# A change to a kernel

A Trainium2 kernel in Tile for eight cores. Each change is traced through the code before it is run; then its result is given, and at the end why.

## The inputs

From the reference program:

~~~python
kernel_name = 'mk_adj_resnorm_d1_adj_r2_5202cc'
~~~

The reference program's inputs, by name, type and shape, before any split over the cores:

~~~text
x: bfloat16 [128, 128, 384]
adj: bfloat16 [128, 128, 128]
L0_gnn_wq: bfloat16 [384, 384]
L0_gnn_bq: bfloat16 [384]
L0_gnn_wk: bfloat16 [384, 384]
L0_gnn_bk: bfloat16 [384]
L0_gnn_wv: bfloat16 [384, 384]
L0_gnn_bv: bfloat16 [384]
L0_gnn_wo: bfloat16 [384, 384]
L0_gnn_bo: bfloat16 [384]
L0_gnn_w1: bfloat16 [384, 1536]
L0_gnn_b1: bfloat16 [1536]
L0_gnn_w2: bfloat16 [1536, 384]
L0_gnn_b2: bfloat16 [384]
L0_gnn_alpha1: bfloat16 [384]
L0_gnn_gamma1: bfloat16 [384]
L0_gnn_alpha2: bfloat16 [384]
L0_gnn_gamma2: bfloat16 [384]
~~~

## The kernel

This version passes the check below.

~~~python
from concourse import bass, mybir
from concourse.libnrt import (
    PhysicalAddress,
    get_dma_mask_from_physical,
    logical_to_physical_core_id,
)
from concourse.masks import make_identity
BF = mybir.dt.bfloat16
F32 = mybir.dt.float32
ACTF = mybir.ActivationFunctionType
ALU = mybir.AluOpType
AX = mybir.AxisListType
ENG = mybir.EngineType
NB = 16
G = 4
NG = NB // G
NL = 2
D = 384
H = 8
DH = 48
FF = 1536
KT = 3
FT = 12
SCALE = DH**-0.5
ROOT_D = D**0.5
def input_shard_spec():
    return {}
def _phys(logical, node):
    return logical_to_physical_core_id(logical, node, trn_type="TRN2")
def kernel(tc, ins, outs):
    nc = tc.nc
    V, S, P, T = nc.vector, nc.scalar, nc.gpsimd, nc.tensor
    out = outs[0]
    w = {k[7:]: v for k, v in ins.items() if k.startswith("L0_gnn_")}
    x_in, adj_in = ins["x"], ins["adj"]
    import contextlib
    with contextlib.ExitStack() as es:
        cst = es.enter_context(tc.sbuf_pool(name="cst", bufs=1))
        big = es.enter_context(tc.sbuf_pool(name="big", bufs=2))
        wk2 = es.enter_context(tc.sbuf_pool(name="wk2", bufs=2))
        sm = es.enter_context(tc.sbuf_pool(name="sm", bufs=8))
        ps = es.enter_context(tc.psum_pool(name="ps", bufs=8))
        def bank(name="bank"):
            return ps.tile([128, 512], F32, name=name, tag="bank")
        def half(tile):
            return tile[:].bitcast(BF)
        rx = cst.tile([128, 7, NL, D], BF, name="rx")
        dpool = es.enter_context(tc.tile_pool(name="dpool", bufs=1, space=bass.MemoryType.DRAM))
        rxd = dpool.tile([7, NB - NL, 128, D], BF, name="rxd")
        res = cst.tile([128, NB, D], BF, name="res")
        x_all = cst.tile([128, NB, D], BF, name="x_all")
        adj_all = cst.tile([128, NB, 128], BF, name="adj_all")
        ident = cst.tile([128, 128], BF, name="ident")
        pid = nc.sync.partition_id()
        def load_x(lo, hi):
            nc.sync.dma_start(out=x_all[:, lo:hi, :],
                              in_=x_in[bass.ds(pid * NB + lo, hi - lo)].rearrange("b p d -> p b d"))
        def load_adj(lo, hi):
            nc.sync.dma_start(out=adj_all[:, lo:hi, :],
                              in_=adj_in[bass.ds(pid * NB + lo, hi - lo)].rearrange("b p d -> p b d"))
        def wload(name, kt, n, eng):
            t = cst.tile([128, kt, n], BF, name=name + "_sb")
            eng.dma_start(out=t[:], in_=w[name].rearrange("(k p) n -> p k n", p=128))
            return t
        vec = cst.tile([28, 128], BF, name="vec")
        V.memset(vec[:], 0.0)
        V.memset(vec[0:1, :].rearrange("o (g c) -> o g c", c=32)[:, :, :16], 1.0)
        warm = cst.tile([128, 512], BF, name="warm")
        V.memset(warm[:], 0.0)
        wqd = wload("wq", KT, D, nc.scalar)
        for i, nme in enumerate(("bq", "bk")):
            lo = 22 + 3 * i
            nc.scalar.dma_start(out=vec[lo : lo + 2, :].rearrange("t (g c) -> t g c", c=32),
                                in_=w[nme].rearrange("(t g e) -> t g e", t=2, e=DH)[:, :, :32])
            nc.scalar.dma_start(out=vec[lo + 2 : lo + 3, :].rearrange("o (g j c) -> o g j c", j=2, c=16),
                                in_=w[nme].rearrange("(o j g e) -> o g j e", o=1, j=2, e=DH)[:, :, :, 32:])
        make_identity(nc, ident[:])
        load_x(0, 2)
        load_x(2, 4)
        wkd = wload("wk", KT, D, nc.sync)
        load_adj(0, 4)
        wv = wload("wv", KT, D, nc.sync)
        nc.sync.dma_start(out=vec[19:22, :], in_=w["bv"].rearrange("(t c) -> t c", c=128))
        wo = wload("wo", KT, D, nc.sync)
        def bcast(name):
            t = cst.tile([128, D], BF, name=name + "_b")
            nc.sync.dma_start(out=t[:], in_=w[name][:].partition_broadcast(128))
            return t
        bo_b = bcast("bo")
        load_x(4, 8)
        load_adj(4, 8)
        nc.sync.dma_start(out=vec[13:16, :], in_=w["alpha1"].rearrange("(t c) -> t c", c=128))
        nc.sync.dma_start(out=vec[16:19, :], in_=w["gamma1"].rearrange("(t c) -> t c", c=128))
        nc.sync.dma_start(out=vec[1:13, :], in_=w["b1"].rearrange("(t c) -> t c", c=128))
        al1_b = bcast("alpha1")
        ga1_b = bcast("gamma1")
        b2_b = bcast("b2")
        w1 = wload("w1", KT, FF, nc.sync)
        load_x(8, 12)
        load_adj(8, 12)
        w2 = wload("w2", FT, D, nc.sync)
        al2_b = bcast("alpha2")
        ga2_b = bcast("gamma2")
        load_x(12, 16)
        load_adj(12, 16)
        mhalf = cst.tile([128, 1], F32, name="mhalf")
        V.memset(mhalf[:], -0.5)
        tick = cst.tile([128, 1], F32, name="tick")
        S.activation(tick[:], mhalf[:], ACTF.Exp)
        wps = bank()
        for _ in range(9):
            T.matmul(wps[:], warm[:, :128], warm[:], start=True, stop=True)
        wqp = cst.tile([128, KT, 3, 128], BF, name="wqp")
        wkp = cst.tile([128, KT, 3, 128], BF, name="wkp")
        def permute(wp, wd):
            src = wd[:].rearrange("p k (h e) -> p k h e", e=DH)
            V.tensor_copy(wp[:, :, 0:2, :].rearrange("p k t (g c) -> p k (t g) c", c=32), src[:, :, :, :32])
            dst = wp[:, :, 2, :].rearrange("p k (g j c) -> p k g j c", j=2, c=16)
            for j in range(2):
                V.tensor_copy(dst[:, :, :, j, :], src[:, :, 4 * j : 4 * j + 4, 32:])
        vtb = cst.tile([128, 28], BF, name="vtb")
        vt = cst.tile([128, 28], F32, name="vt")
        modd = cst.tile([128, 1], F32, name="modd")
        bqs = cst.tile([128, 3], F32, name="bqs")
        def consts_qk():
            tp = bank()
            T.transpose(half(tp)[:, :28], vec[:], ident[:28, :28])
            V.tensor_copy(vt[:, 22:28], half(tp)[:, 22:28])
            V.tensor_copy(vt[:, 0:1], half(tp)[:, 0:1])
            V.tensor_scalar(out=bqs[:], in0=vt[:, 22:25], scalar1=SCALE, scalar2=None, op0=ALU.mult)
            V.tensor_scalar(out=modd[:], in0=vt[:, 0:1], scalar1=-1.0, scalar2=1.0, op0=ALU.mult, op1=ALU.add)
        bo_c = cst.tile([128, D], F32, name="bo_c")
        b1c = cst.tile([128, FT], F32, name="b1c")
        gb_b = cst.tile([128, D], BF, name="gb_b")
        al2_f = cst.tile([128, D], F32, name="al2_f")
        def consts_late():
            tp = bank()
            T.transpose(half(tp)[:, :28], vec[:], ident[:28, :28])
            V.tensor_copy(vtb[:, 19:22], half(tp)[:, 19:22])
            p = bank()
            for k in range(KT):
                T.matmul(p[:, :D], vtb[:, 19 + k : 20 + k].to_broadcast([128, 128]), wo[:, k, :],
                         start=k == 0, stop=k == KT - 1)
            V.tensor_add(bo_c[:], p[:, :D], bo_b[:])
        def consts_ffn():
            tp = bank()
            T.transpose(half(tp)[:, :28], vec[:], ident[:28, :28])
            V.tensor_copy(vtb[:, 1:19], half(tp)[:, 1:19])
            V.tensor_copy(vt[:, 1:19], half(tp)[:, 1:19])
            p2 = bank()
            for f in range(FT):
                for k in range(KT):
                    T.matmul(p2[:, f : f + 1], w1[:, k, f * 128 : (f + 1) * 128], vtb[:, 16 + k : 17 + k],
                             start=k == 0, stop=k == KT - 1)
            V.tensor_add(b1c[:], vt[:, 1:13], p2[:, :FT])
            for k in range(KT):
                V.tensor_scalar(out=w1[:, k, :], in0=w1[:, k, :], scalar1=vt[:, 13 + k : 14 + k], scalar2=None,
                                op0=ALU.mult)
            V.tensor_scalar(out=al2_f[:], in0=al2_b[:], scalar1=ROOT_D, scalar2=None, op0=ALU.mult)
        def inv_root(dst, src, eps):
            P.tensor_scalar(out=dst[:], in0=src, scalar1=eps, scalar2=None, op0=ALU.add)
            P.tensor_tensor(out=dst[:], in0=dst[:], in1=mhalf[:], op=ALU.pow)
        st = {}
        rl_all = cst.tile([128, NB, H], F32, name="rl_all")
        et_all = cst.tile([128, NB, 128], BF, name="et_all")
        vs = []
        for i in range(8):
            v = cst.tile([128, H, DH + 1], BF, name=f"v{i}")
            P.memset(v[:, :, DH : DH + 1], 1.0)
            vs.append(v)
        def stage_ax(g, k):
            d = st.setdefault(g, {})
            if k == 0:
                d["xT"] = big.tile([128, KT, 512], BF, name="xT")
                d["qT"] = big.tile([128, 3, 512], BF, name="qT")
                d["kT"] = big.tile([128, 4, 512], BF, name="kT")
                d["x1T"] = big.tile([128, KT, 512], BF, name="x1T")
            tp = bank("ax")
            for b in range(G):
                T.transpose(half(tp)[:, b * 128 : (b + 1) * 128], x_all[:, g * G + b, k * 128 : (k + 1) * 128],
                            ident[:])
            V.tensor_copy(d["xT"][:, k, :], half(tp)[:, :512])
        def stage_aj(g):
            tp = bank("aj")
            for b in range(G):
                T.transpose(half(tp)[:, b * 128 : (b + 1) * 128], adj_all[:, g * G + b, :], ident[:])
            S.activation(et_all[:, g * G : (g + 1) * G, :].rearrange("p b k -> p (b k)"), half(tp)[:, :512], ACTF.Exp)
        def stage_aq(g, t):
            d = st[g]
            p = bank("aq")
            for k in range(KT):
                T.matmul(p[:], wqp[:, k, t, :], d["xT"][:, k, :], start=k == 0, stop=k == KT - 1)
            S.activation(d["qT"][:, t, :], p[:], ACTF.Identity, bias=bqs[:, t : t + 1], scale=SCALE)
        def stage_ak(g, t):
            d = st[g]
            p = bank("ak")
            for k in range(KT):
                T.matmul(p[:], wkp[:, k, t, :], d["xT"][:, k, :], start=k == 0, stop=k == KT - 1)
            bias = vt[:, 25 + t : 26 + t]
            if t < 2:
                V.tensor_scalar(out=d["kT"][:, t, :], in0=p[:], scalar1=bias, scalar2=None, op0=ALU.add)
            else:
                V.tensor_scalar(out=d["kT"][:, 2, :], in0=p[:], scalar1=bias, scalar2=vt[:, 0:1], op0=ALU.add,
                                op1=ALU.mult)
                V.tensor_scalar(out=d["kT"][:, 3, :], in0=p[:], scalar1=bias, scalar2=modd[:], op0=ALU.add,
                                op1=ALU.mult)
        def stage_av(g, b):
            p = bank("av")
            for k in range(KT):
                T.matmul(p[:, :D], st[g]["xT"][:, k, b * 128 : (b + 1) * 128], wv[:, k, :], start=k == 0,
                         stop=k == KT - 1)
            S.activation(vs[(g * G + b) % 8][:, :, :DH], p[:, :D].rearrange("p (h c) -> p h c", c=DH), ACTF.Copy)
        bt = {}
        def stage_b1(i0):
            d = st[i0 // G]
            sp = [bank("b1") for _ in range(4)]
            for b in range(2):
                cs = slice((i0 + b) % G * 128, ((i0 + b) % G + 1) * 128)
                for j in range(2):
                    for g in range(4):
                        r = slice(32 * g, 32 * g + 32)
                        o = sp[g][:, (b * 2 + j) * 128 : (b * 2 + j + 1) * 128]
                        T.matmul(o, d["kT"][r, j, cs], d["qT"][r, j, cs], start=True, stop=False,
                                 tile_position=(32 * g, 0))
                    for g in range(4):
                        r = slice(32 * g, 32 * g + 32)
                        o = sp[g][:, (b * 2 + j) * 128 : (b * 2 + j + 1) * 128]
                        T.matmul(o, d["kT"][r, 2 + j, cs], d["qT"][r, 2, cs], start=False, stop=True,
                                 tile_position=(32 * g, 0))
            pe = wk2.tile([128, 4, 2, 2, 128], BF, name="pe")
            for g in range(4):
                S.activation(pe[:, g].rearrange("p b j q -> p (b j q)"), sp[g][:], ACTF.Exp)
            for b in range(2):
                pr = wk2.tile([128, 4, 2, 128], BF, name="pr", bufs=4)
                bt[i0 + b] = {"pr": pr}
                V.tensor_tensor(out=pr[:], in0=pe[:, :, b],
                                in1=et_all[:, i0 + b, :].unsqueeze(1).unsqueeze(1).to_broadcast([128, 4, 2, 128]),
                                op=ALU.mult)
        def stage_b2a(i):
            e = bt[i]
            e["xb"] = xb = wk2.tile([128, D], F32, name="xb", bufs=4)
            P.tensor_tensor(out=xb[:], in0=x_all[:, i, :], in1=bo_c[:], op=ALU.add)
            cx = bank("b2a")
            v = vs[i % 8]
            for h in range(H):
                T.matmul(cx[:, h * 49 : (h + 1) * 49], e["pr"][:, h % 4, h // 4, :], v[:, h, :],
                         start=True, stop=True)
            c3 = cx[:, : H * 49].rearrange("p (h c) -> p h c", c=49)
            rl = rl_all[:, i, :]
            V.reciprocal(rl, c3[:, :, DH])
            e["cxn"] = cxn = wk2.tile([128, H, DH], BF, name="cxn")
            V.tensor_tensor(out=cxn[:], in0=c3[:, :, :DH], in1=rl.unsqueeze(2).to_broadcast([128, H, DH]), op=ALU.mult)
        def stage_b2b(i):
            e = bt[i]
            ct = bank("b2b")
            cf = e["cxn"][:].rearrange("p h c -> p (h c)")
            for k in range(KT):
                T.transpose(half(ct)[:, k * 128 : (k + 1) * 128], cf[:, k * 128 : (k + 1) * 128], ident[:])
            e["cT"] = cT = wk2.tile([128, D], BF, name="cT")
            V.tensor_copy(cT[:], half(ct)[:, :D])
        def stage_b3(i):
            e = bt[i]
            ao = bank("b3")
            for k in range(KT):
                T.matmul(ao[:, :D], e["cT"][:, k * 128 : (k + 1) * 128], wo[:, k, :], start=k == 0, stop=k == KT - 1)
            r = wk2.tile([128, D], F32, name="r")
            V.tensor_tensor(out=r[:], in0=ao[:, :D], in1=e["xb"][:], op=ALU.add)
            sq = wk2.tile([128, D], BF, name="sq")
            ss = sm.tile([128, 1], F32, name="ss")
            S.activation(sq[:], r[:], ACTF.Square, accum_out=ss[:])
            rs = sm.tile([128, 1], F32, name="rs")
            inv_root(rs, ss[:], 1e-6 * D)
            e["rn"] = rn = wk2.tile([128, D], BF, name="rn")
            P.tensor_scalar(out=rn[:], in0=r[:], scalar1=rs[:], scalar2=ROOT_D, op0=ALU.mult, op1=ALU.mult)
        def stage_b4(i):
            e, d = bt.pop(i), st[i // G]
            cs = slice(i % G * 128, (i % G + 1) * 128)
            rt = bank("b4")
            for k in range(KT):
                T.transpose(half(rt)[:, k * 128 : (k + 1) * 128], e["rn"][:, k * 128 : (k + 1) * 128], ident[:])
            V.tensor_copy(d["x1T"][:, :, cs], half(rt)[:, :D].rearrange("p (k q) -> p k q", k=KT))
            rr = wk2.tile([128, D], BF, name="rr", bufs=14)
            d["rr", i] = rr
            P.tensor_tensor(out=rr[:], in0=e["rn"][:], in1=al1_b[:], op=ALU.mult)
            P.tensor_tensor(out=rr[:], in0=rr[:], in1=gb_b[:], op=ALU.add)
        def stage_c(g, f):
            d = st[g]
            if f == 0:
                d["hT"] = big.tile([128, FT, 512], BF, name="hT")
            p = bank("cc")
            for k in range(KT):
                T.matmul(p[:], w1[:, k, f * 128 : (f + 1) * 128], d["x1T"][:, k, :], start=k == 0, stop=k == KT - 1)
            S.activation(d["hT"][:, f, :], p[:], ACTF.Silu, bias=b1c[:, f : f + 1])
        def stage_d(i):
            d = st[i // G]
            cs = slice(i % G * 128, (i % G + 1) * 128)
            y = bank("dd")
            for f in range(FT):
                T.matmul(y[:, :D], d["hT"][:, f, cs], w2[:, f, :], start=f == 0, stop=f == FT - 1)
            xg = wk2.tile([128, D], BF, name="xg")
            V.tensor_tensor(out=xg[:], in0=x_all[:, i, :], in1=ga2_b[:], op=ALU.add)
            s = wk2.tile([128, D], F32, name="s")
            V.tensor_tensor(out=s[:], in0=y[:, :D], in1=d["rr", i][:], op=ALU.add)
            sq = wk2.tile([128, D], BF, name="sq")
            ss = sm.tile([128, 1], F32, name="ss")
            S.activation(sq[:], s[:], ACTF.Square, accum_out=ss[:])
            rs = sm.tile([128, 1], F32, name="rs")
            inv_root(rs, ss[:], 1e-6 * D)
            z = wk2.tile([128, D], BF, name="z")
            V.scalar_tensor_tensor(out=z[:], in0=s[:], scalar=rs[:], in1=al2_f[:], op0=ALU.mult, op1=ALU.mult)
            u = wk2.tile([128, D], BF, name="u")
            V.tensor_tensor(out=u[:], in0=z[:], in1=xg[:], op=ALU.add)
            bs = sm.tile([128, 6], F32, name="bs")
            V.bn_stats(out=bs[:], in_=u[:])
            mv = sm.tile([128, 2], F32, name="mv")
            V.bn_aggr(out=mv[:], in_=bs[:])
            rs3 = sm.tile([128, 1], F32, name="rs3")
            inv_root(rs3, mv[:, 1:2], 1e-5)
            V.tensor_scalar(out=res[:, i, :], in0=u[:], scalar1=mv[:, 0:1], scalar2=rs3[:], op0=ALU.subtract,
                            op1=ALU.mult)
        chunks = [(0, 4), (4, 8), (8, 12), (12, 14), (14, 16)]
        def landing(r, lo, hi):
            if lo >= NB - NL:
                return rx[:, r, lo - NB + NL : hi - NB + NL, :]
            return rxd[r, lo:hi].rearrange("b p d -> p b d")
        def landed(lo, hi):
            return rx[:, :, lo - NB + NL : hi - NB + NL, :] if lo >= NB - NL else rxd[:, lo:hi]
        def send(cc, c):
            lo, hi = chunks[c]
            for arm in tc.SwitchCoreId([ENG.Pool], n=256):
                rank, node = arm.logical % 8, arm.node_id_4
                base = arm.logical - rank
                if rank:
                    dst = _phys(base, node)
                    pa = PhysicalAddress.from_phys(dst, node_id=node)
                    cc.remote_dma(landing(rank - 1, lo, hi), res[:, lo:hi, :], remote_sem=cc.sems[c], pid=pa.pnc,
                                  routing_id=pa.rid, dma_engine_mask=get_dma_mask_from_physical(int(arm) % 128, dst))
                else:
                    n = sum(bin(get_dma_mask_from_physical(_phys(base + r, node), int(arm) % 128)).count("1")
                            for r in range(1, 8))
                    cc.wait_entry_barrier(synchronizes=[])
                    cc.wait_inc(cc.sems[c], n, acquire=[landed(lo, hi)])
        def store(c):
            lo, hi = chunks[c]
            for arm in tc.SwitchCoreId([ENG.SP], n=256):
                if arm.logical % 8 == 0:
                    nc.sync.dma_start(out=out[lo:hi].rearrange("b p d -> p b d"), in_=res[:, lo:hi, :])
                    for r in range(1, 8):
                        nc.sync.dma_start(out=out[r * NB + lo : r * NB + hi].rearrange("b p d -> p b d"),
                                          in_=landing(r - 1, lo, hi))
        with tc.collective(replica_groups=[list(range(8))], shared_outs=[rx[:], rxd[:]], sems=len(chunks)) as cc:
            send_after = {hi - 1: c for c, (lo, hi) in enumerate(chunks)}
            def dd(i):
                if 0 <= i < NB:
                    stage_d(i)
                    if i in send_after:
                        send(cc, send_after[i])
            with contextlib.nullcontext():
                for k in range(KT):
                    stage_ax(0, k)
                permute(wqp, wqd)
                consts_qk()
                permute(wkp, wkd)
                for t in range(3):
                    stage_aq(0, t)
                    stage_ak(0, t)
                stage_aj(0)
                for b in range(G):
                    stage_av(0, b)
                fa = {"x": stage_ax, "j": stage_aj, "k": stage_ak, "q": stage_aq, "v": stage_av}
                slot_a = {2: [("k", 0)], 4: [("q", 0)], 5: [("k", 1)], 7: [("q", 1)], 8: [("k", 2)], 10: [("q", 2)]}
                for g in range(NG + 2):
                    def next_a(*units):
                        if g + 1 < NG:
                            for u in units:
                                fa[u[0]](g + 1, *u[1:])
                    next_a(("j",))
                    if g < NG:
                        stage_b1(g * G)
                    next_a(("x", 0), ("x", 1), ("x", 2))
                    if g < NG:
                        stage_b1(g * G + 2)
                    next_a(("v", 0), ("v", 1), ("v", 2), ("v", 3))
                    if g == 0:
                        consts_late()
                    if g == 1:
                        consts_ffn()
                    for s in range(FT):
                        if g == 0 and s == 3:
                            V.tensor_add(gb_b[:], ga1_b[:], b2_b[:])
                        if 0 <= g - 1 < NG:
                            stage_c(g - 1, s)
                        if s % 3 == 0:
                            dd((g - 2) * G + s // 3)
                        if g < NG:
                            for n in range(G):
                                i, o = g * G + n, s - 2 * n
                                if o == 0:
                                    stage_b2a(i)
                                if o == 1:
                                    stage_b2b(i)
                                if o == 2:
                                    stage_b3(i)
                                if o == 4:
                                    stage_b4(i)
                        next_a(*slot_a.get(s, []))
            for c in range(len(chunks)):
                store(c)
~~~

## The check

Each version is built for the chip and then run in the instruction-level simulator with its race detector on. The run must end, and the outputs must be finite and agree with the reference within bounds. A version can fail by a data race, a semaphore race, a deadlock, NaN or inf, wrong values, a read of memory that it has not written, or a refusal by the build. The simulator fills memory that was never written with NaN and refuses most reads of bytes that still belong to an earlier tile. Tile gives a tile its slot at its first write; tiles of one tag take their slots in the order in which the code first writes them, while other ready work may be reordered; a deadlock over slots is found when the kernel is built.

## Change 1, to the kernel above

~~~diff
--- before.py
+++ after.py
@@ -62,17 +62,19 @@
             t = cst.tile([128, kt, n], BF, name=name + "_sb")
             eng.dma_start(out=t[:], in_=w[name].rearrange("(k p) n -> p k n", p=128))
             return t
-        vec = cst.tile([28, 128], BF, name="vec")
-        V.memset(vec[:], 0.0)
-        V.memset(vec[0:1, :].rearrange("o (g c) -> o g c", c=32)[:, :, :16], 1.0)
+        vq = cst.tile([7, 128], BF, name="vq")
+        vo = cst.tile([3, 128], BF, name="vo")
+        vf = cst.tile([18, 128], BF, name="vf")
+        V.memset(vq[0:1, :], 0.0)
+        V.memset(vq[0:1, :].rearrange("o (g c) -> o g c", c=32)[:, :, :16], 1.0)
         warm = cst.tile([128, 512], BF, name="warm")
         V.memset(warm[:], 0.0)
         wqd = wload("wq", KT, D, nc.scalar)
         for i, nme in enumerate(("bq", "bk")):
-            lo = 22 + 3 * i
-            nc.scalar.dma_start(out=vec[lo : lo + 2, :].rearrange("t (g c) -> t g c", c=32),
+            lo = 1 + 3 * i
+            nc.scalar.dma_start(out=vq[lo : lo + 2, :].rearrange("t (g c) -> t g c", c=32),
                                 in_=w[nme].rearrange("(t g e) -> t g e", t=2, e=DH)[:, :, :32])
-            nc.scalar.dma_start(out=vec[lo + 2 : lo + 3, :].rearrange("o (g j c) -> o g j c", j=2, c=16),
+            nc.scalar.dma_start(out=vq[lo + 2 : lo + 3, :].rearrange("o (g j c) -> o g j c", j=2, c=16),
                                 in_=w[nme].rearrange("(o j g e) -> o g j e", o=1, j=2, e=DH)[:, :, :, 32:])
         make_identity(nc, ident[:])
         load_x(0, 2)
@@ -80,7 +82,7 @@
         wkd = wload("wk", KT, D, nc.sync)
         load_adj(0, 4)
         wv = wload("wv", KT, D, nc.sync)
-        nc.sync.dma_start(out=vec[19:22, :], in_=w["bv"].rearrange("(t c) -> t c", c=128))
+        nc.sync.dma_start(out=vo[:], in_=w["bv"].rearrange("(t c) -> t c", c=128))
         wo = wload("wo", KT, D, nc.sync)
         def bcast(name):
             t = cst.tile([128, D], BF, name=name + "_b")
@@ -89,9 +91,9 @@
         bo_b = bcast("bo")
         load_x(4, 8)
         load_adj(4, 8)
-        nc.sync.dma_start(out=vec[13:16, :], in_=w["alpha1"].rearrange("(t c) -> t c", c=128))
-        nc.sync.dma_start(out=vec[16:19, :], in_=w["gamma1"].rearrange("(t c) -> t c", c=128))
-        nc.sync.dma_start(out=vec[1:13, :], in_=w["b1"].rearrange("(t c) -> t c", c=128))
+        nc.sync.dma_start(out=vf[12:15, :], in_=w["alpha1"].rearrange("(t c) -> t c", c=128))
+        nc.sync.dma_start(out=vf[15:18, :], in_=w["gamma1"].rearrange("(t c) -> t c", c=128))
+        nc.sync.dma_start(out=vf[0:12, :], in_=w["b1"].rearrange("(t c) -> t c", c=128))
         al1_b = bcast("alpha1")
         ga1_b = bcast("gamma1")
         b2_b = bcast("b2")
@@ -112,50 +114,54 @@
             T.matmul(wps[:], warm[:, :128], warm[:], start=True, stop=True)
         wqp = cst.tile([128, KT, 3, 128], BF, name="wqp")
         wkp = cst.tile([128, KT, 3, 128], BF, name="wkp")
-        def permute(wp, wd):
+        def permute(wp, wd, copy):
             src = wd[:].rearrange("p k (h e) -> p k h e", e=DH)
-            V.tensor_copy(wp[:, :, 0:2, :].rearrange("p k t (g c) -> p k (t g) c", c=32), src[:, :, :, :32])
+            copy(wp[:, :, 0:2, :].rearrange("p k t (g c) -> p k (t g) c", c=32), src[:, :, :, :32])
             dst = wp[:, :, 2, :].rearrange("p k (g j c) -> p k g j c", j=2, c=16)
             for j in range(2):
-                V.tensor_copy(dst[:, :, :, j, :], src[:, :, 4 * j : 4 * j + 4, 32:])
-        vtb = cst.tile([128, 28], BF, name="vtb")
-        vt = cst.tile([128, 28], F32, name="vt")
+                copy(dst[:, :, :, j, :], src[:, :, 4 * j : 4 * j + 4, 32:])
+        vtq = cst.tile([128, 7], F32, name="vtq")
+        vto = cst.tile([128, 3], BF, name="vto")
+        vtf = cst.tile([128, 18], F32, name="vtf")
+        vtg = cst.tile([128, 3], BF, name="vtg")
         modd = cst.tile([128, 1], F32, name="modd")
         bqs = cst.tile([128, 3], F32, name="bqs")
+        def columns(rows, n):
+            tp = bank()
+            T.transpose(half(tp)[:, :n], rows[:], ident[:n, :n])
+            return half(tp)
         def consts_qk():
-            tp = bank()
-            T.transpose(half(tp)[:, :28], vec[:], ident[:28, :28])
-            V.tensor_copy(vt[:, 22:28], half(tp)[:, 22:28])
-            V.tensor_copy(vt[:, 0:1], half(tp)[:, 0:1])
-            V.tensor_scalar(out=bqs[:], in0=vt[:, 22:25], scalar1=SCALE, scalar2=None, op0=ALU.mult)
-            V.tensor_scalar(out=modd[:], in0=vt[:, 0:1], scalar1=-1.0, scalar2=1.0, op0=ALU.mult, op1=ALU.add)
+            tp = columns(vq, 7)
+            V.tensor_copy(vtq[:], tp[:, :7])
+            V.tensor_scalar(out=bqs[:], in0=vtq[:, 1:4], scalar1=SCALE, scalar2=None, op0=ALU.mult)
+            V.tensor_scalar(out=modd[:], in0=vtq[:, 0:1], scalar1=-1.0, scalar2=1.0, op0=ALU.mult, op1=ALU.add)
         bo_c = cst.tile([128, D], F32, name="bo_c")
         b1c = cst.tile([128, FT], F32, name="b1c")
         gb_b = cst.tile([128, D], BF, name="gb_b")
         al2_f = cst.tile([128, D], F32, name="al2_f")
         def consts_late():
-            tp = bank()
-            T.transpose(half(tp)[:, :28], vec[:], ident[:28, :28])
-            V.tensor_copy(vtb[:, 19:22], half(tp)[:, 19:22])
+            tp = columns(vo, 3)
+            V.tensor_copy(vto[:], tp[:, :3])
             p = bank()
             for k in range(KT):
-                T.matmul(p[:, :D], vtb[:, 19 + k : 20 + k].to_broadcast([128, 128]), wo[:, k, :],
+                T.matmul(p[:, :D], vto[:, k : k + 1].to_broadcast([128, 128]), wo[:, k, :],
                          start=k == 0, stop=k == KT - 1)
             V.tensor_add(bo_c[:], p[:, :D], bo_b[:])
         def consts_ffn():
-            tp = bank()
-            T.transpose(half(tp)[:, :28], vec[:], ident[:28, :28])
-            V.tensor_copy(vtb[:, 1:19], half(tp)[:, 1:19])
-            V.tensor_copy(vt[:, 1:19], half(tp)[:, 1:19])
+            tp = columns(vf, 18)
+            V.tensor_copy(vtf[:], tp[:, :18])
+            V.tensor_copy(vtg[:], tp[:, 15:18])
             p2 = bank()
             for f in range(FT):
                 for k in range(KT):
-                    T.matmul(p2[:, f : f + 1], w1[:, k, f * 128 : (f + 1) * 128], vtb[:, 16 + k : 17 + k],
+                    T.matmul(p2[:, f : f + 1], w1[:, k, f * 128 : (f + 1) * 128], vtg[:, k : k + 1],
                              start=k == 0, stop=k == KT - 1)
-            V.tensor_add(b1c[:], vt[:, 1:13], p2[:, :FT])
-            for k in range(KT):
-                V.tensor_scalar(out=w1[:, k, :], in0=w1[:, k, :], scalar1=vt[:, 13 + k : 14 + k], scalar2=None,
+            V.tensor_add(b1c[:], vtf[:, 0:12], p2[:, :FT])
+            for k in range(KT):
+                V.tensor_scalar(out=w1[:, k, :], in0=w1[:, k, :], scalar1=vtf[:, 12 + k : 13 + k], scalar2=None,
                                 op0=ALU.mult)
+        def consts_gb():
+            V.tensor_add(gb_b[:], ga1_b[:], b2_b[:])
             V.tensor_scalar(out=al2_f[:], in0=al2_b[:], scalar1=ROOT_D, scalar2=None, op0=ALU.mult)
         def inv_root(dst, src, eps):
             P.tensor_scalar(out=dst[:], in0=src, scalar1=eps, scalar2=None, op0=ALU.add)
@@ -186,23 +192,25 @@
                 T.transpose(half(tp)[:, b * 128 : (b + 1) * 128], adj_all[:, g * G + b, :], ident[:])
             S.activation(et_all[:, g * G : (g + 1) * G, :].rearrange("p b k -> p (b k)"), half(tp)[:, :512], ACTF.Exp)
         def stage_aq(g, t):
-            d = st[g]
-            p = bank("aq")
-            for k in range(KT):
-                T.matmul(p[:], wqp[:, k, t, :], d["xT"][:, k, :], start=k == 0, stop=k == KT - 1)
-            S.activation(d["qT"][:, t, :], p[:], ACTF.Identity, bias=bqs[:, t : t + 1], scale=SCALE)
+            stage_aq_evac(g, t, stage_qk(g, t, wqp))
         def stage_ak(g, t):
-            d = st[g]
-            p = bank("ak")
-            for k in range(KT):
-                T.matmul(p[:], wkp[:, k, t, :], d["xT"][:, k, :], start=k == 0, stop=k == KT - 1)
-            bias = vt[:, 25 + t : 26 + t]
+            stage_ak_evac(g, t, stage_qk(g, t, wkp))
+        def stage_qk(g, t, wp):
+            p = bank("qk")
+            for k in range(KT):
+                T.matmul(p[:], wp[:, k, t, :], st[g]["xT"][:, k, :], start=k == 0, stop=k == KT - 1)
+            return p
+        def stage_aq_evac(g, t, p):
+            S.activation(st[g]["qT"][:, t, :], p[:], ACTF.Identity, bias=bqs[:, t : t + 1], scale=SCALE)
+        def stage_ak_evac(g, t, p):
+            kT = st[g]["kT"]
+            bias = vtq[:, 4 + t : 5 + t]
             if t < 2:
-                V.tensor_scalar(out=d["kT"][:, t, :], in0=p[:], scalar1=bias, scalar2=None, op0=ALU.add)
+                V.tensor_scalar(out=kT[:, t, :], in0=p[:], scalar1=bias, scalar2=None, op0=ALU.add)
             else:
-                V.tensor_scalar(out=d["kT"][:, 2, :], in0=p[:], scalar1=bias, scalar2=vt[:, 0:1], op0=ALU.add,
+                V.tensor_scalar(out=kT[:, 2, :], in0=p[:], scalar1=bias, scalar2=vtq[:, 0:1], op0=ALU.add,
                                 op1=ALU.mult)
-                V.tensor_scalar(out=d["kT"][:, 3, :], in0=p[:], scalar1=bias, scalar2=modd[:], op0=ALU.add,
+                V.tensor_scalar(out=kT[:, 3, :], in0=p[:], scalar1=bias, scalar2=modd[:], op0=ALU.add,
                                 op1=ALU.mult)
         def stage_av(g, b):
             p = bank("av")
@@ -355,54 +363,48 @@
                     stage_d(i)
                     if i in send_after:
                         send(cc, send_after[i])
+            first = """S0 v0 v1 S2 v2 v3 X0 X1 X2 late a0 a1 K0 a2 a3 Q0 b0 b1 K1 b2 b3 Q1 o0 o1 gb K2 o2 o3 Q2 J
+                V0 V1 n0 n1 V2 V3 n2 n3"""
+            steady = """J S0 X0 X1 X2 S2 V0 V1 d0 c0 a0 ffn c1 K0 b0 a1 c2 o0 d1 b1 Q0 c3 o1 n0 a2 c4 K1 b2 d2 c5 o2 n1
+                a3 Q1 c6 b3 c7 K2 o3 d3 n2 c8 Q2 c9 V2 c10 V3 n3 c11"""
+            def run(g, order):
+                fa = {"X": stage_ax, "J": lambda g, _: stage_aj(g), "K": stage_ak, "Q": stage_aq, "V": stage_av}
+                fb = {"S": stage_b1, "a": stage_b2a, "b": stage_b2b, "o": stage_b3, "n": stage_b4}
+                for u in order.split():
+                    if u == "late":
+                        consts_late()
+                    elif u == "gb":
+                        consts_gb()
+                    elif u == "ffn":
+                        if g == 1:
+                            consts_ffn()
+                    else:
+                        f, n = u[0], int(u[1:] or 0)
+                        if f in fa and 0 <= g + 1 < NG:
+                            fa[f](g + 1, n)
+                        if f in fb and 0 <= g < NG:
+                            fb[f](g * G + n)
+                        if f == "v":
+                            stage_av(g, n)
+                        if f == "c" and 0 <= g - 1 < NG:
+                            stage_c(g - 1, n)
+                        if f == "d" and 0 <= g - 2 < NG:
+                            dd((g - 2) * G + n)
             with contextlib.nullcontext():
                 for k in range(KT):
                     stage_ax(0, k)
-                permute(wqp, wqd)
+                permute(wqp, wqd, V.tensor_copy)
+                permute(wkp, wkd, S.copy)
+                p0, p1 = stage_qk(0, 0, wqp), stage_qk(0, 1, wqp)
                 consts_qk()
-                permute(wkp, wkd)
+                stage_aq_evac(0, 0, p0)
+                stage_aq_evac(0, 1, p1)
+                stage_aq(0, 2)
+                stage_aj(0)
                 for t in range(3):
-                    stage_aq(0, t)
                     stage_ak(0, t)
-                stage_aj(0)
-                for b in range(G):
-                    stage_av(0, b)
-                fa = {"x": stage_ax, "j": stage_aj, "k": stage_ak, "q": stage_aq, "v": stage_av}
-                slot_a = {2: [("k", 0)], 4: [("q", 0)], 5: [("k", 1)], 7: [("q", 1)], 8: [("k", 2)], 10: [("q", 2)]}
-                for g in range(NG + 2):
-                    def next_a(*units):
-                        if g + 1 < NG:
-                            for u in units:
-                                fa[u[0]](g + 1, *u[1:])
-                    next_a(("j",))
-                    if g < NG:
-                        stage_b1(g * G)
-                    next_a(("x", 0), ("x", 1), ("x", 2))
-                    if g < NG:
-                        stage_b1(g * G + 2)
-                    next_a(("v", 0), ("v", 1), ("v", 2), ("v", 3))
-                    if g == 0:
-                        consts_late()
-                    if g == 1:
-                        consts_ffn()
-                    for s in range(FT):
-                        if g == 0 and s == 3:
-                            V.tensor_add(gb_b[:], ga1_b[:], b2_b[:])
-                        if 0 <= g - 1 < NG:
-                            stage_c(g - 1, s)
-                        if s % 3 == 0:
-                            dd((g - 2) * G + s // 3)
-                        if g < NG:
-                            for n in range(G):
-                                i, o = g * G + n, s - 2 * n
-                                if o == 0:
-                                    stage_b2a(i)
-                                if o == 1:
-                                    stage_b2b(i)
-                                if o == 2:
-                                    stage_b3(i)
-                                if o == 4:
-                                    stage_b4(i)
-                        next_a(*slot_a.get(s, []))
+                run(0, first)
+                for g in range(1, NG + 2):
+                    run(g, steady)
             for c in range(len(chunks)):
                 store(c)
~~~

### Trace

1. Hunks, in diff order.
- `vec` [28,128] splits into `vq` [7,128], `vo` [3,128] and `vf` [18,128]; the memsets touch only row 0 of `vq`.
- The bq/bk loads move to `vq` rows 1–6, bv to `vo`, and alpha1/gamma1/b1 to `vf` rows 12–14, 15–17 and 0–11.
- `permute` takes a copy function.
- `vtb`/`vt` become `vtq`, `vto`, `vtf` and `vtg`. `columns` transposes into a bank. `consts_gb` takes over `gb_b` and `al2_f`.
- `stage_aq`/`stage_ak` split into `stage_qk` plus evacuations, with the bk bias read from `vtq` and the bq bias from `bqs`.
- The main loop becomes the order strings `first` and `steady`, run by `run(g, order)`. This moves every stage and the `consts_*` calls.

2. Is every row of `vq` written before its transpose, now that `memset(vec[:])` is gone? Row 0 gets `V.memset(vq[0:1, :], 0.0)`. For i=0, lo=1: rows 1–2 are viewed as (g c) with c=32, 4·32=128 columns, all written; row 3 is 4·2·16=128, all written. For i=1, lo=4: rows 4–5 and row 6, likewise. All seven rows are complete. `vo[:]` takes 3×128=384 values of bv. `vf` takes 12+3+3=18 rows. No unwritten row remains.

3. Do the renumbered columns match? Old 22:25 (bq) is now `vtq[:, 1:4]`; old 25+t (bk) is `4 + t`; the mask, old column 0, is `vtq[:, 0:1]`. Old b1 at 1:13 is `vtf[:, 0:12]`; old alpha1 at 13+k is `vtf[:, 12 + k : 13 + k]`; old gamma1 at 16+k is `vtg[:, k : k + 1]`, copied from `tp[:, 15:18]`. All agree.

4. Are the odd transposes safe? `columns(vq, 7)` and `columns(vo, 3)` write an odd number of bf16 elements. The Trainium skill's PSUM page says that an odd count zeroes the half-word after the last element. That half-word is column 7 or column 3, and only `:7` and `:3` are read. `tp[:, 15:18]` starts at byte 30, which the same page allows for reads at a multiple of the element size. The pointer scalars `vtq` and `modd` are both F32, so they share a dtype. These hold.

5. `permute(wkp, wkd, S.copy)`: ScalarE reads and writes SBUF in bf16, and each AP has one partition dim and three free dims, so the operands are legal. The writes (t 0–1, then t 2 with j 0 and 1) cover `wkp` before `stage_ak(0, t)` reads it.

6. Banks around `p0, p1`: two are held, `columns(vq, 7)` takes a third, and then the evacuations free the two. Eight slots suffice. `bqs` is written in `consts_qk()` before `stage_aq_evac(0, 0, p0)`. Closed.

7. Order `first`, g=0: S0 v0 v1 S2 v2 v3 X0–X2 late a0 a1 K0 a2 a3 Q0 b0 b1 …. `bo_c` is written by `late` before a0 reads it. `gb_b` is written by `gb` (between o1 and K2) before n0 reads it. `al2_f` comes in the same call, while its first reader `stage_d(0)` runs at g=2. J, after Q2, fills `et_all` for group 1 before S0 of run 1. V0–V3 write `vs` 4–7. All producers come first.

8. Can slots deadlock in `first`? `cxn` has 2 slots and a0–a3 precede b0. The `cxn` write of a2 waits for b0's transposes. b0 takes a bank after those of a0, a1, K0, a2, a3 and Q0. Only the banks of a2 and a3 must stay held; a0, a1, K0 and Q0 evacuate on their own. So b0 can be scheduled ahead of the waiting VectorE op, and it frees the slot. `cT` of b2 waits for o0, whose bank follows those of b2, b3 and Q1; again at most two are stuck. `rn` of o2 waits for n0, whose bank follows o2, o3, Q2, J, V0 and V1. The banks of o2 and o3 are freed by the `r` writes; `r` needs the slots of o0 and o1, freed by their `rn`. No cycle appears. `pr` has 4 slots for 4 blocks.

9. Order `steady`, g=1, walked token by token.
- J → `stage_aj(2)`; S0 → `stage_b1(4)`.
- X0, X1, X2 for group 2; S2 → `stage_b1(6)`; V0, V1 for group 2.
- d0: `0 <= g - 2` is 0 <= -1, so it is skipped.
- c0: `0 <= g - 1 < NG` is 0 <= 0 < 4, so `stage_c(0, 0)` runs.
- a0 → `stage_b2a(4)`.
- ffn: g == 1, so `consts_ffn()` runs.
- c1 → `stage_c(0, 1)`.
So c0 precedes ffn by two tokens.

10. What does `stage_c(0, 0)` read? Its matmuls take `w1[:, k, 0:128]`, loaded by DMA, and `x1T` of group 0, filled by n0–n3 of `first`. Its evacuation is `S.activation(d["hT"][:, f, :], p[:], ACTF.Silu, bias=b1c[:, f : f + 1])`, with f=0, so it reads `b1c[:, 0:1]`.

11. Does anything write `b1c` earlier? The only writer is `V.tensor_add(b1c[:], vtf[:, 0:12], p2[:, :FT])` inside `consts_ffn`. `run` calls it only at the token `ffn` with g == 1, and `first` has no such token. No memset touches `b1c`, and it has a private tag in `cst`. At c0 the tile therefore has no write behind it, not even a slot, since Tile gives the slot at the first write. Could reordering put the write ahead? No: dependencies follow the code's order, so a read traced first makes the later write wait behind it. The old loop called `consts_ffn()` before `for s in range(FT)`, hence before `stage_c(0, 0)`; the new order loses that.

12. Second effect of the same misplacement: `w1` is scaled in place by alpha1 inside `consts_ffn`, so c0 of group 0 multiplies unscaled weights. That would give wrong values in `hT[:, 0, :]` even with a written bias. It is met together with the unwritten bias and ranks behind it.

13. Remaining places. `rr` has 14 slots and at most 12 are live, since d0–d3 free group g−2. `hT` with 2 slots: c0 at run g reuses the buffer of group g−3, whose last reader is d3 of run g−1. `x1T` alternates likewise. Sends occur in block order through `dd`, and the runs up to g=5 cover all 16 blocks. No fault here.

14. Weighing: the renamed constants, odd transposes, slots and send order all close. One fault is certain on every schedule: `stage_c(0, 0)` reads `b1c[:, 0:1]` before its sole writer. Should the read get as far as running, it would find NaN-filled bytes that `Silu` would carry into `hT`, but the read of never-written memory comes before any NaN result or wrong value. The forecast is a failure on the unwritten read.

Verdict before the run: it reads memory that it has not written, or goes out of bounds (chance of passing: 3 in 100).

### Result

The version read memory that it had not written, or went out of bounds.

~~~text
concourse.bass_interp.WorkerFailure: Worker process crashed during simulation: 1 (exit code 1), 2 (exit code 1), 3 (exit code 1), 4 (exit code 1), 5 (exit code 1), 6 (exit code 1), 7 (exit code 1), 8 (exit code 1)
Worker 1 raised RuntimeError: Attempt to read data for sbuf tensor b1c_194 (id: 38) accessed memory that's uninitialized
(The other workers' errors are in this exception's `raised`, and on stderr.)
~~~

## Trying a fix

Step 11 found this fault: the message's `b1c_194` (id 38) is the `b1c` tile, and token `c0` in `steady` reads it before `ffn` writes it. The repair places `ffn` before `c0`, which also supplies step 12's scaled `w1`.

~~~diff
--- before.py
+++ after.py
@@ -366,5 +366,5 @@
             first = """S0 v0 v1 S2 v2 v3 X0 X1 X2 late a0 a1 K0 a2 a3 Q0 b0 b1 K1 b2 b3 Q1 o0 o1 gb K2 o2 o3 Q2 J
                 V0 V1 n0 n1 V2 V3 n2 n3"""
-            steady = """J S0 X0 X1 X2 S2 V0 V1 d0 c0 a0 ffn c1 K0 b0 a1 c2 o0 d1 b1 Q0 c3 o1 n0 a2 c4 K1 b2 d2 c5 o2 n1
+            steady = """J S0 X0 X1 X2 S2 V0 V1 d0 ffn c0 a0 c1 K0 b0 a1 c2 o0 d1 b1 Q0 c3 o1 n0 a2 c4 K1 b2 d2 c5 o2 n1
                 a3 Q1 c6 b3 c7 K2 o3 d3 n2 c8 Q2 c9 V2 c10 V3 n3 c11"""
             def run(g, order):
~~~

At g=1 `consts_ffn()` now writes all 12 columns of `b1c` and scales `w1` before `stage_c(0, 0)`, after `p2` has read the unscaled weights. The call uses two of the eight banks, both freed by VectorE copies or the add. Slots of `cxn`, `cT`, `rn`, `hT` and `rr` recount without a cycle. The remaining risk is a second fault in runs 1 to 5 that the crash hid. Chance of passing: 93 in 100.

The patched version passed the check.

The pass confirms, in the simulator, that `ffn` before `c0` gives `b1c` its write and `w1` its scaling in time; the patched version was not run on a chip. The patch cures the fault. It gives up only the placing of `c0 a0` ahead of `ffn`. A call of `consts_ffn()` between `run(0, first)` and the loop, with the token removed, would by the code also mend it (not run).

## Why change 1 failed

The deciding rule comes from the check: a version can fail by a read of memory that it has not written. Dependencies follow the code's order, so a read that the code issues before the write does not wait for it. Before the change, `if g == 1: consts_ffn()` stood ahead of `for s in range(FT)` and so ahead of the first `stage_c`.

By the code a chip would be harmed (not run): `hT[:, 0, :]` of group 0 would come from stale bias bytes and unscaled weights.

The trace in hindsight. The forecast was right. Steps 9 to 11 decided it: the token walk gave the order, and the search for writers of the bias tile found one. The failing run does not test step 12's unscaled `w1`, since it stopped at the bias; the patched version does not have that fault, as the same token move orders both. Its pass shows, in the simulator, no second fault in the split constant rows, the odd transposes, the slots or the later groups.

To carry over. When hand-written order strings replace a loop, locate the token that runs each one-time constant setup and check that it precedes the first token that reads any tile it writes or rescales in place, here `b1c` and `w1`.
